# A change to a kernel

A Trainium2 kernel in raw Bass for eight cores. Each change is traced through the code before it is run; then its result is given, and at the end why.

## The inputs

The reference program's inputs, by name, type and shape, before any split over the cores:

~~~text
x: float32 [8, 256, 128]
ctx_1024: float32 [8, 256, 128]
g_xattn: float32 [4]
g_ffn: float32 [4]
L0_xattn_igate_kernel: float32 [384, 4]
L0_xattn_igate_bias: float32 [4]
L0_xattn_fgate_kernel: float32 [384, 4]
L0_xattn_fgate_bias: float32 [4]
L0_xattn_rms_scale: float32 [32]
L0_ffn_router_w: float32 [128, 8]
L0_ffn_w1: float32 [8, 128, 512]
L0_ffn_b1: float32 [8, 512]
L0_ffn_w2: float32 [8, 512, 128]
L0_ffn_b2: float32 [8, 128]
L0_ffn_gamma: float32 [8, 128]
L0_ffn_beta: float32 [8, 128]
L1_xattn_Wq: float32 [128, 128]
L1_xattn_Wk: float32 [128, 128]
L1_xattn_Wv: float32 [128, 128]
L1_ffn_router_w: float32 [32, 128]
L1_ffn_router_bias: float32 [32]
L1_ffn_gate_w: float32 [32, 128, 128]
L1_ffn_up_w: float32 [32, 128, 128]
L1_ffn_down_w: float32 [32, 128, 128]
L1_ffn_sgate_w: float32 [512, 128]
L1_ffn_sup_w: float32 [512, 128]
L1_ffn_sdown_w: float32 [128, 512]
L2_xattn_Wq: float32 [128, 128]
L2_xattn_Wkv: float32 [16, 128]
L2_xattn_Wc: float32 [128, 128]
L2_ffn_q_w: float32 [128, 128]
L2_ffn_q_b: float32 [128]
L2_ffn_k_w: float32 [128, 64]
L2_ffn_k_b: float32 [64]
L2_ffn_v_w: float32 [128, 64]
L2_ffn_v_b: float32 [64]
L2_ffn_o_w: float32 [128, 128]
L2_ffn_o_b: float32 [128]
L2_ffn_router_w: float32 [128, 8]
L2_ffn_router_b: float32 [8]
L2_ffn_w1: float32 [8, 128, 256]
L2_ffn_b1: float32 [8, 256]
L2_ffn_w2: float32 [8, 256, 128]
L2_ffn_b2: float32 [8, 128]
L3_xattn_Wq: float32 [128, 128]
L3_xattn_bq: float32 [128]
L3_xattn_Wk: float32 [128, 128]
L3_xattn_bk: float32 [128]
L3_xattn_Wv: float32 [128, 128]
L3_xattn_bv: float32 [128]
L3_ffn_gate_w: float32 [8, 128]
L3_ffn_lb_bias: float32 [8]
L3_ffn_w1: float32 [8, 128, 128]
L3_ffn_w2: float32 [8, 128, 128]
L3_ffn_cfc: float32 [128, 128]
L3_ffn_cproj: float32 [128, 128]
~~~

## The kernel

This version passes the check below. Parts that the changes do not touch are left out, as marked.

~~~python
from contextlib import ExitStack
import numpy as np
import concourse.bass as bass
from concourse import mybir
F32 = mybir.dt.float32
F16 = mybir.dt.float16
BF16 = mybir.dt.bfloat16
U32 = mybir.dt.uint32
ALU = mybir.AluOpType
ACT = mybir.ActivationFunctionType
X_AXIS = mybir.AxisListType.X
CORES = 8
P = 128
N, D = 256, 128
T = N // P
NHEAD = 16
BLK = 32
HG = P // BLK
GROUPS = NHEAD // HG
NEG = -1e30
BIG = 3e38
LN_EPS = 1e-5
SHIFT = 1024.0
W_SCALE = 64.0
WARM = (0, 8, 9, 8, 7, 2, 8, 12)
WARM_TURNED = (0, 3, 2, 3, 2, 2, 2, 3)
WARM_OUT = (4, 1)
WARM_UP = 8
PIECE = 1024
RING = 4
class Steps:
    def __init__(self, sem):
        self.sem, self.n = sem, 0
    def inc(self, ins):
        ins.then_inc(self.sem, 1)
        self.n += 1
    def link(self, eng, ins):
        ins.then_inc(self.sem, 1)
        self.n += 1
        eng.wait_ge(self.sem, self.n)
# ... lines 41 to 56 left out
def ln_std(nc, k, act, i):
    for t in range(T):
        act.wait_ge(k.ln_var, T * i + t + 1)
        nc.scalar.activation(k.std[:, t:t + 1], k.mv[:, t, 1:2], ACT.Sqrt, bias=k.ln_eps[:, 0:1]).then_inc(k.ln_std, 1)
def turned(k, i, t):
    return k.ps[:, (7, 6 if i else 4)[t], 0:P]
def warm_up(nc, k, products, bank=5):
    for _ in range(products):
        nc.tensor.matmul(k.ps[:, bank, :], k.shift_zeros[:, 0:P], k.shift_zeros[:, :], start=True, stop=True)
def ln_tensor(nc, k, pe, i, prep=(), after=None):
    for p in prep:
        p.tensor(pe)
    if after is not None:
        pe.wait_ge(after, 8)
    if WARM[i]:
        warm_up(nc, k, WARM[i])
    for t in range(T):
        pe.wait_ge(k.ln_xn, T * i + t + 1)
        nc.tensor.transpose(turned(k, i, t), k.xn[:, t, :], k.ident).then_inc(k.ln_tp, 1)
    if WARM_TURNED[i]:
        warm_up(nc, k, WARM_TURNED[i])
def ln_scalar(nc, k, act, i, prep=()):
    for p in prep:
        p.scalar(act)
    if i:
        ln_std(nc, k, act, i)
    for t in range(T):
        act.wait_ge(k.ln_tp, T * i + t + 1)
        nc.scalar.activation(k.xnT[:, t * P:(t + 1) * P], turned(k, i, t), ACT.Copy).then_inc(k.ln_T, 1)
class Loads:
    def __init__(self, nc, k):
        self.k = k
        self.s = {n: k.sem("in_" + n) for n in ("x", "early", "ctx", "first", "first_rows", "consts", "l0f_aux", "l0f_dn", "l1x", "l1f_dn", "l2x",
                                                "l2m", "l3x", "l2f_dn", "l3f_dn")}
        self.s_piece = [k.sem(f"in_piece{i}") for i in range(RING)]
        self.s_hi, self.s_lo = k.sem("piece_hi"), k.sem("piece_lo")
        self.pieces = []
        for tag in ("l0f", "l1f", "l2f", "l3f"):
            cols = k.d[tag + "_up"].shape[1]
            for a in range(0, cols, PIECE):
                self.pieces.append((tag, a, min(PIECE, cols - a), k.up_at[tag] + a))
        self.first = {tag: [p[0] for p in self.pieces].index(tag) for tag in ("l0f", "l1f", "l2f", "l3f")}
    def whole(self, nc, sp, name, dst, src):
        sp.dma_start(dst[:, :], src).then_inc(self.s[name], 16)
    def piece(self, nc, sp, p):
        tag, a, n, _ = self.pieces[p]
        if p >= RING:
            sp.wait_ge(self.s_lo, p - RING + 1)
        sp.dma_start(self.k.ring[:, p % RING, 0:n], self.k.d[tag + "_up"][:, a:a + n]).then_inc(self.s_piece[p % RING], 16)
    def make_hi(self, nc, act, p, part=0, parts=1, scale=True):
        _, _, n, at = self.pieces[p]
        if part == 0:
            act.wait_ge(self.s_piece[p % RING], 16 * (p // RING + 1))
        a, b = n * part // parts, n * (part + 1) // parts
        piece = self.k.ring[:, p % RING, a:b]
        ins = nc.scalar.activation(self.k.w_hi[:, at + a:at + b], piece, ACT.Copy, scale=W_SCALE)
        if scale:
            ins = nc.scalar.activation(piece, piece, ACT.Copy, scale=W_SCALE)
        if part == parts - 1:
            ins.then_inc(self.s_hi, 1)
    def make_lo(self, nc, pool, p, part=0, parts=1):
        _, _, n, at = self.pieces[p]
        if part == 0:
            pool.wait_ge(self.s_hi, p + 1)
        a, b = n * part // parts, n * (part + 1) // parts
        ins = nc.gpsimd.tensor_tensor(self.k.w_lo[:, at + a:at + b], self.k.ring[:, p % RING, a:b], self.k.w_hi[:, at + a:at + b],
                                      ALU.subtract)
        if part == parts - 1:
            ins.then_inc(self.s_lo, 1)
    def scale_lo(self, nc, dve, p):
        _, _, n, at = self.pieces[p]
        dve.wait_ge(self.s_hi, p + 1)
        nc.vector.scalar_tensor_tensor(self.k.w_lo[:, at:at + n], self.k.ring[:, p % RING, 0:n], W_SCALE, self.k.w_hi[:, at:at + n],
                                       ALU.mult, ALU.subtract).then_inc(self.s_lo, 1)
    def need(self, pe, tag, col):
        pe.wait_ge(self.s_lo, self.first[tag] + col // PIECE + 1)
# ... lines 133 to 162 left out
def mlstm(nc, k, prep):
    NH, HD = 4, 32
    W3 = N + P
    SCALE = float(1.0 / np.sqrt(HD))
# ... lines 167 to 186 left out
    L = k.loads
# ... lines 188 to 190 left out
    def tensor(pe):
# ... lines 192 to 205 left out
        def scores(r):
            hs = slice(HD * r, HD * (r + 1))
            st = k.ps[:, r, :]
            nc.tensor.matmul(st[:, 0:N], k.ctxT[hs, 0:P], k.xnT[hs, :], start=True, stop=True)
            nc.tensor.matmul(st[:, N:W3], k.ctxT[hs, P:N], k.xnT[hs, P:N], start=True, stop=True).then_inc(s_st, 1)
        def mask(r):
            nc.tensor.matmul(lg_bank(r)[:, 0:W3], k.identb[:, :], k.cmask[:, :], start=True, stop=False, skip_group_check=True)
        def log_decay(r):
            lg = lg_bank(r)
            sel = k.head_row[:, r * P:(r + 1) * P]
            nc.tensor.matmul(lg[:, 0:N], sel, rows, start=False, stop=False, skip_group_check=True)
            nc.tensor.matmul(lg[:, N:W3], sel, rows[:, P:N], start=False, stop=True, skip_group_check=True).then_inc(s_lg, 1)
        def weigh(r):
            pe.wait_ge(s_c, r + 1)
            c = cT[r % 2]
            nc.tensor.matmul(out[:, 0, r, :], c[:, 0:P], Vm[:, 0, r, :], start=True, stop=True)
            nc.tensor.matmul(out[:, 1, r, :], c[:, P:N], Vm[:, 0, r, :], start=True, stop=False)
            nc.tensor.matmul(out[:, 1, r, :], c[:, N:W3], Vm[:, 1, r, :], start=False, stop=True).then_inc(s_o, 1)
        def turn(i, src):
            for t in range(T):
                at = NH * (2 * i + t)
                ins = nc.tensor.transpose(cols_psum[:, at:at + NH], src[:, t * P:(t + 1) * P], k.ident[0:NH, 0:NH])
            ins.then_inc(s_tp, 1)
# ... lines 229 to 235 left out
        mask(2)
        turn(0, a_)
        pe.wait_ge(L.s["first_rows"], 16)
        pe.wait_ge(s_ntop, 1)
# ... lines 240 to 243 left out
        pe.wait_ge(s_cols, 1)
        turn(1, em)
        pe.wait_ge(s_v, 1)
        for r in range(NH):
            weigh(r)
            if r:
                warm_up(nc, k, 1, 4 + r)
# ... lines 251 to 289 left out
    def pool(pool):
        pool.wait_ge(L.s["ctx"], 16)
        nc.gpsimd.tensor_copy(Vm[:, :, :, 0:HD], k.ctx[:, :, :].rearrange("p t (h e) -> p t h e", h=NH)).then_inc(s_v, 1)
# ... lines 293 to 351 left out
class Feed:
    def __init__(self, nc, k, tag, ln, E, K, kind, router, bias=None, guard=None):
        self.nc, self.k, self.tag, self.ln, self.E, self.K, self.kind = nc, k, tag, ln, E, K, kind
        self.router, self.bias, self.guard = router, bias, guard
        self.s_xh, self.s_xl, self.s_logits, self.s_arg, self.s_exp, self.s_G = k.feed_sems
        self.at = ("l0f", "l1f", "l2f", "l3f").index(tag) + 1
        E, K = self.E, self.K
        cut = lambda at, n: k.misc[:, at:at + T * n].rearrange("p (t e) -> p t e", t=T)
        self.pick, self.left = cut(0, E + 8), cut(96, E + 8)
        self.raw, self.ex, self.mask, self.pm = [cut(192 + 64 * i, E) for i in range(4)]
        self.top, self.one = cut(448, 8), k.misc[:, 464:464 + T]
        self.logits = k.ps[:, 7, N:N + T * E].rearrange("p (t e) -> p t e", t=T)
    def inputs_scalar(self, act, prep=()):
        nc, k = self.nc, self.k
        for p in prep:
            p.scalar(act)
        ln_std(nc, k, act, self.ln)
        self.turned_scalar(act)
    def turned_scalar(self, act):
        nc, k = self.nc, self.k
        for t in range(T):
            act.wait_ge(k.ln_tp, T * self.ln + t + 1)
            nc.scalar.activation(k.xh[:, t * P:(t + 1) * P], turned(k, self.ln, t), ACT.Copy).then_inc(self.s_xh, 1)
            nc.scalar.activation(k.xnT[:, t * P:(t + 1) * P], turned(k, self.ln, t), ACT.Copy).then_inc(k.ln_T, 1)
        nc.scalar.preload_act_table_set("gelu_and_others" if self.kind == "softmax_top" else "exp_and_others")
    def inputs_vector(self, dve):
        k = self.k
        for t in range(T):
            dve.wait_ge(k.ln_T, T * self.ln + t + 1)
            cols = slice(t * P, (t + 1) * P)
            self.nc.vector.tensor_tensor(k.xl[:, cols], k.xnT[:, cols], k.xh[:, cols], ALU.subtract).then_inc(self.s_xl, 1)
    def logits_tensor(self, pe, ready, count):
        nc, k = self.nc, self.k
        pe.wait_ge(ready, count)
        for t in range(T):
            ins = nc.tensor.matmul(self.logits[:, t, :], k.xnT[:, t * P:(t + 1) * P], self.router, start=True, stop=True)
        ins.then_inc(self.s_logits, 1)
    def exp_scalar(self, act):
        act.wait_ge(self.s_arg, self.at)
        if self.kind == "softmax_top":
            self.nc.scalar.activation(self.ex, self.ex, ACT.Tanh).then_inc(self.s_exp, 1)
        elif self.kind == "sigmoid":
            self.nc.scalar.activation(self.ex, self.raw, ACT.Exp, scale=-1.0).then_inc(self.s_exp, 1)
        else:
            self.nc.scalar.activation(self.ex, self.ex, ACT.Exp).then_inc(self.s_exp, 1)
    def pads_vector(self, dve):
        self.nc.vector.memset(self.pick[:, :, self.E:], BIG)
# ... lines 399 to 423 left out
    def weigh_vector(self, dve, midway=None, scale=1.0):
# ... lines 425 to 442 left out
        else:
            st.link(dve, nc.vector.tensor_tensor(pm, ex, self.mask, ALU.mult))
        if midway is not None:
            midway()
        st.link(dve, nc.vector.tensor_reduce(one, pm, X_AXIS, ALU.add))
        if self.guard is not None:
            st.link(dve, nc.vector.tensor_scalar(one, one, self.guard[1], None, self.guard[0]))
        st.link(dve, nc.vector.reciprocal(one, one))
        nc.vector.scalar_tensor_tensor(k.G[:, :, 0:E], pm, scale, by_token, ALU.mult, ALU.mult).then_inc(self.s_G, 1)
        dve.wait_ge(self.s_G, self.at)
    def up(self, pe, out, col):
        nc, k = self.nc, self.k
        at = k.up_at[self.tag] + col
        for n, (w, x) in enumerate(((k.w_hi, k.xh), (k.w_lo, k.xh), (k.w_hi, k.xl))):
            ins = nc.tensor.matmul(out, w[:, at:at + P], x[:, :], start=(n == 0), stop=(n == 2))
        return ins
def normed_experts(nc, k, ln, prep=(), packs=()):
# ... lines 460 to 463 left out
    H = [k.P32[:, i, :].rearrange("p (f n) -> p f n", f=NF) for i in range(R)]
# ... lines 465 to 474 left out
    bank = lambda e, b: k.ps[:, b, 0:N]
# ... lines 476 to 482 left out
        def downs(e):
            pe.wait_ge(s_act, NF * (e + 1))
            if e == 0:
                pe.wait_ge(L.s["l0f_dn"], 16)
            if e >= R:
                pe.wait_ge(s_R, e - R + 1)
            for t in range(T):
                for b in range(NF):
                    w2 = k.dn[tag][:, (e * NF + b) * P:(e * NF + b + 1) * P]
                    ins = nc.tensor.matmul(down(e)[:, t, :], H[e % R][:, b, t * P:(t + 1) * P], w2, start=(b == 0), stop=(b == NF - 1))
            ins.then_inc(s_dn, 1)
# ... lines 494 to 512 left out
    def guard(act, e):
        act.wait_ge(s_var, e + 1)
        nc.scalar.activation(frs[e % 2], fmv[e % 2][:, :, 1], ACT.Identity, bias=k.norm_eps).then_inc(s_std, 1)
    def scalar(act):
# ... lines 517 to 521 left out
        for e in range(E):
            if e >= R:
                act.wait_ge(s_dn, e - R + 1)
            for b in range(NF):
                i = e * NF + b
                act.wait_ge(s_up, i + 1)
                nc.scalar.activation(H[e % R][:, b, :], k.ps[:, b, 0:N], ACT.Gelu, bias=b1[:, i:i + 1],
                                     scale=1.0 / W_SCALE).then_inc(s_act, 1)
                if i % 2 and 1 <= e < 7:
                    L.make_hi(nc, act, 4 + (e - 1) // 2, (i // 2 - 2) % 4, 4)
            if e >= 2:
# ... lines 533 to 543 left out
        def residual(e):
            if e >= R:
                pool.wait_ge(s_R, e - R + 1)
            nc.gpsimd.tensor_tensor(xb[e % 2], k.xn[:, :, :], b2[:, e * D:(e + 1) * D].unsqueeze(1).to_broadcast([P, T, D]),
                                    ALU.add).then_inc(s_xb, 1)
# ... lines 549 to 585 left out
        def weighted(e):
            if e < E - 1:
                dve.wait_ge(s_fw, e + 1)
            else:
                dve.wait_ge(s_std, E)
                st.link(dve, nc.vector.reciprocal(frs[1], frs[1]))
                st.link(dve, nc.vector.tensor_tensor(fw[1], frs[1], k.G[:, :, e:e + 1].rearrange("p t e -> p (t e)"), ALU.mult))
            for t in range(T):
                ins = nc.vector.scalar_tensor_tensor(k.x[:, t, :], Z[e % 2][:, t, :], fw[e % 2][:, t:t + 1], k.x[:, t, :], ALU.mult, ALU.add)
            st.link(dve, ins)
# ... lines 596 to 604 left out
class Gated:
    LAG = 2
# ... lines 607 to 620 left out
    def cols(self, u):
        return N * (2 if self.kind == "gelu" else len(self.units[u]))
    def banks(self, u):
        es = self.units[u]
        if self.kind == "swiglu":
            at = 2 * (u % self.ring)
            return [(at, [2 * e for e in es]), (at + 1, [2 * e + 1 for e in es])]
        return [(u % 4, [2 * es[0], 2 * es[0] + 1] if self.kind == "gelu" else es)]
    def sums(self, u):
        es = self.units[u]
        if self.kind == "gelu":
            return [[(2 * es[0] + i, i) for i in range(2)]]
        if u in self.shared:
            return [[(e, i) for i, e in enumerate(es)]]
        return [[(e, i)] for i, e in enumerate(es)]
    def steps(self):
        return range(len(self.units) + self.LAG)
    def tensor(self, pe):
# ... lines 639 to 642 left out
        for s in self.steps():
            if s < U:
                self.ups(pe, s)
            if s >= self.LAG:
                self.down(pe, s - self.LAG)
            if self.b2 is not None and s == self.LAG:
                self.turn_gates(pe)
            if self.b2 is not None and s == self.LAG + 1:
                pe.wait_ge(self.s_GT, 1)
                for t in range(T):
# ... lines 653 to 672 left out
    def shared_experts(self):
        return [e for u in self.shared for e in self.units[u]]
# ... lines 675 to 683 left out
        for bank, blocks in banks:
# ... lines 685 to 687 left out
    def turn_gates(self, pe):
        nc, k, f = self.nc, self.k, self.f
        pe.wait_ge(f.s_G, f.at)
        for t in range(T):
            ins = nc.tensor.transpose(k.ps[0:8, 5, t * P:(t + 1) * P], k.G[:, t, 0:8], k.ident)
        ins.then_inc(self.s_Gtp, 1)
    def scalar(self, act):
# ... lines 695 to 697 left out
        for s in self.steps():
            if s < U:
# ... lines 700 to 708 left out
                else:
                    if s >= 2:
                        act.wait_ge(self.s_raw, s - 1)
                    nc.scalar.activation(self.sg[s % 2][:, 0:n], k.ps[:, bank, 0:n],
                                         ACT.Silu if self.kind == "swiglu" else ACT.Relu, scale=1.0 / W_SCALE).then_inc(self.s_act, 1)
            if self.b2 is not None and s == self.LAG + 1:
                act.wait_ge(self.s_Gtp, 1)
                nc.scalar.activation(k.GTf[0:8, :], k.ps[0:8, 5, 0:N], ACT.Copy).then_inc(self.s_GT, 1)
# ... lines 717 to 720 left out
    def pool(self, pool):
        if self.late is not None:
            pool.wait_ge(self.f.s_G, self.f.at)
            self.k.loads.make_lo(self.nc, pool, self.late)
        for _, p in self.make:
            self.k.loads.make_lo(self.nc, pool, p)
    def hidden(self, dve, u):
        nc, k, n = self.nc, self.k, self.cols(u)
        dve.wait_ge(self.s_act, u + 1)
        dve.wait_ge(self.s_up, len(self.banks(0)) * (u + 1))
        if u >= self.RAW:
            dve.wait_ge(self.s_dn, u - self.RAW + 1)
        nc.vector.scalar_tensor_tensor(self.raw[u % self.RAW][:, 0:n], k.ps[:, self.banks(u)[-1][0], 0:n], 1.0 / W_SCALE,
                                       self.sg[u % 2][:, 0:n], ALU.mult, ALU.mult).then_inc(self.s_raw, 1)
    def add(self, dve, u):
# ... lines 736 to 738 left out
        for n, blocks in enumerate(self.sums(u)):
            g = blocks[0][0] // 2 if self.kind == "gelu" else blocks[0][0] - len(self.shared_experts())
            for t in range(T):
                gate = self.scale if u in self.shared else k.G[:, t, g:g + 1]
                ins = nc.vector.scalar_tensor_tensor(k.x[:, t, :], self.y(u)[:, n * N + t * P:n * N + (t + 1) * P], gate, k.x[:, t, :],
                                                     ALU.mult, ALU.add)
                if last and n == len(self.sums(u)) - 1 and self.done is not None:
                    ins.then_inc(self.done, 1)
            if last and n == len(self.sums(u)) - 1:
                if self.done is None:
                    st.link(dve, ins)
# ... lines 750 to 754 left out
    def vector(self, dve):
# ... lines 756 to 769 left out
        for s in self.steps():
            if early <= s < U and self.kind != "gelu":
                self.hidden(dve, s)
            if self.b2 is not None and s == U - 1:
                dve.wait_ge(self.s_b2, 1)
                st.link(dve, nc.vector.tensor_tensor(k.x[:, :, :], k.x[:, :, :], k.ps[:, 7, 0:N].rearrange("p (t d) -> p t d", t=T),
# ... lines 776 to 779 left out
    def tensor(pe):
        ln_tensor(nc, k, pe, ln, prep)
        g.tensor(pe)
    def scalar(act):
        g.f.inputs_scalar(act, prep)
        g.scalar(act)
    def pool(pool):
        g.pool(pool)
    def vector(dve):
        ln_vector(nc, k, dve, ln, prep)
        g.f.pads_vector(dve)
        g.f.inputs_vector(dve)
        g.vector(dve)
    return dict(tensor=tensor, scalar=scalar, gpsimd=pool, vector=vector)
def values_psum(k, a, bank, t):
    return k.ps[:, bank, t * P:t * P + NHEAD * a.dv].rearrange("p (h e) -> p h e", e=a.dv)
def values_copy(nc, k, a, bank):
    for t in range(T):
        ins = nc.scalar.activation(a.V[:, t, :, 0:a.dv], values_psum(k, a, bank, t), ACT.Copy)
    return ins
class ContextKeys:
    def __init__(self, nc, k, a, part, bank, place=None):
        self.nc, self.k, self.a, self.part, self.bank = nc, k, a, part, bank
        self.place = part if place is None else place
        self.s_p, self.s_hi, self.s_packed = a.key_sems[:3]
        self.groups = [(g, k.ps[:, bank, c:c + N]) for g, c in ((2 * part, 0), (2 * part + 1, N))] if part < 2 else None
    def tensor(self, pe):
# ... lines 807 to 811 left out
        else:
            for t in range(T):
                out = k.ps[:, self.bank, t * P:(t + 1) * P]
                ins = nc.tensor.matmul(out, k.ctxT[:, t * P:(t + 1) * P], a.w["v"], start=True, stop=a.bias_v is None)
                if a.bias_v is not None:
                    ins = nc.tensor.matmul(out, k.ones[0:1, :], a.bias_v[0:1, :], start=False, stop=True)
        ins.then_inc(self.s_p, 1)
    def scalar(self, act):
        nc, k, a = self.nc, self.k, self.a
        act.wait_ge(self.s_p, self.place + 1)
        if self.groups:
            if a.bias is not None:
                act.wait_ge(a.s_sb, 1)
            if self.part:
# ... lines 826 to 835 left out
    def vector(self, dve):
        nc, k, a = self.nc, self.k, self.a
        if not self.groups:
            return
        dve.wait_ge(self.s_hi, self.place + 1)
        if a.after is not None:
            dve.wait_ge(a.after.s_place, a.PLACED)
        for g, kk in self.groups:
# ... lines 844 to 847 left out
                ins = nc.vector.scalar_tensor_tensor(a.K[:, g, :], kk, a.bias[:, 4 + g:5 + g], hi, ALU.add, ALU.add)
        ins.then_inc(self.s_packed, 1)
class ContextChoice:
    def __init__(self, nc, k, a, biased, banks):
        self.nc, self.k, self.a, self.biased, self.banks = nc, k, a, biased, banks
        self.s_p, self.s_hi = k.sem("choice_projected"), k.sem("choice_hi")
        self.kv = k.ps[:, banks[1], 0:T * 16].rearrange("p (t e) -> p t e", t=T)
    def tensor(self, pe):
        nc, k, a = self.nc, self.k, self.a
        pe.wait_ge(k.loads.s[a.in_sem], 16)
        for t in range(T):
            nc.tensor.matmul(self.kv[:, t, :], k.ctxT[:, t * P:(t + 1) * P], a.w["kv"], start=True, stop=True)
        nc.tensor.matmul(k.ps[:, self.banks[0], 0:N], a.w["full"], k.ctxT[:, :], start=True, stop=True).then_inc(self.s_p, 1)
    def spread(self, part):
        return self.k.Kc[:, :, :].rearrange("p t (j r) -> p t j r", j=HG)[:, :, :, 2 + 8 * part:10 + 8 * part]
    def keys(self):
        return self.kv[:, :, 0:8].unsqueeze(2).to_broadcast([P, T, HG, 8])
    def scalar(self, act):
        nc, k = self.nc, self.k
        act.wait_ge(k.s_fill, 3)
        act.wait_ge(self.s_p, 1)
        for part in (0, 2):
            nc.scalar.activation(self.spread(part), self.keys(), ACT.Copy)
        nc.scalar.activation(k.Vc[:, :, 0, :], self.kv[:, :, 8:16], ACT.Copy).then_inc(self.s_hi, 1)
        nc.scalar.activation(k.choice[:, :], k.ps[:, self.banks[0], 0:N], ACT.Copy).then_inc(self.s_hi, 1)
    def vector(self, dve):
        nc, k = self.nc, self.k
        dve.wait_ge(self.s_hi, 1)
        nc.vector.tensor_tensor(self.spread(1), self.keys(), self.spread(0), ALU.subtract)
        nc.vector.tensor_tensor(k.Vc[:, :, 1, :], self.kv[:, :, 8:16], k.Vc[:, :, 0, :], ALU.subtract)
        for a in self.biased:
            dve.wait_ge(k.loads.s[a.in_sem], 16)
            nc.vector.tensor_scalar(a.signed[:, 0:4], a.bias[:, 0:4], a.sign_q, None, ALU.mult)
            nc.vector.tensor_scalar(a.signed[:, 4:8], a.bias[:, 4:8], a.sign_k, k.shift_rows, ALU.mult, ALU.add).then_inc(a.s_sb, 1)
class Attention:
    PLACED = 16 * NHEAD
    UNITS = 2 * GROUPS
    def __init__(self, nc, k, n, tag, ln, kd, dv, scale, w, K, V, in_sem, keys, bias=None, bias_v=None, done=None):
        self.done, self.after, self.split = done, None, None
        self.nc, self.k, self.n, self.tag, self.ln, self.kd, self.dv, self.scale = nc, k, n, tag, ln, kd, dv, scale
        self.w, self.K, self.V, self.in_sem, self.keys, self.bias, self.bias_v = w, K, V, in_sem, keys, bias, bias_v
        self.own, self.mqa = keys == "own", keys == "chosen"
        self.sign_q, self.sign_k = [k.signs[:, c:c + 1] for c in ((0, 1) if kd == 8 else (2, 3))]
        (self.s_pj, self.s_hi, self.s_prep, self.s_mx, self.s_rd, self.s_nm, self.s_mt, self.s_qa, self.s_st, self.s_ex,
         self.s_pv, self.s_ot, self.s_otp) = k.attention_sems
        self.b_pj = self.b_hi = self.b_prep = self.b_nm = self.b_mt = self.b_qa = self.b_pv = self.b_ot = GROUPS * n
        self.b_mx = self.b_rd = NHEAD * n
        self.b_st = self.b_ex = self.UNITS * n
        if bias is not None:
            self.s_sb, self.signed = k.sem(f"{tag}_signed_bias"), k.signed[:, 8 * (n % 2):8 * (n % 2) + 8]
        if keys == "ctx":
            self.key_sems = [k.sem(f"{tag}_keys_{n}") for n in ("projected", "hi", "packed", "placed")]
            self.s_place = self.key_sems[3]
        if self.own:
            self.s_v, self.s_vc = [k.sem(f"{tag}_values{x}") for x in ("", "_copied")]
        if self.mqa:
            self.select_sems()
        self.OT = [k.ps[:, 6 + g % 2, 0:N] for g in range(GROUPS)]
        self.OS = [k.PL_f32[:, g * N:(g + 1) * N] for g in range(GROUPS)]
        self.O = k.ps[:, 2:4, :].rearrange("p t (h e) -> p t h e", h=NHEAD)
        self.MT = [k.ps[:, b, N:N + P].bitcast(F16) for b in (6, 6, 7, 6)]
        self.mx = k.small[:, 0:16].rearrange("p (r t j) -> p r t j", r=2, t=T)
        self.rs = k.small[:, 16:16 + T * NHEAD].rearrange("p (t h) -> p t h", t=T)
        self.attn = k.attn[:, :, 0:NHEAD * dv].rearrange("p t (h e) -> p t h e", h=NHEAD)
    def head(self, j):
        return slice(BLK * j, BLK * (j + 1))
    def place_keys(self, nc, sp):
        k = self.k
        sp.wait_ge(k.s_fill, 3)
        for g in range(GROUPS):
            sp.wait_ge(self.key_sems[2], g // 2 + 1)
            for j in range(HG):
                sp.dma_start(k.KZ[self.head(j), g, j, :], self.K[self.head(j), g, :]).then_inc(self.s_place, 16)
    def rows(self, j):
        return self.head(j) if self.own else slice(0, P)
    def head_keys(self, g, j):
        return self.K[self.head(j), g, :] if self.own else self.k.KZ[:, 0 if self.mqa else g, j, :]
    def q_psum(self, g):
        return self.k.ps[:, (7, 5, 4, 7)[g], 0:N]
    def k_psum(self, g):
        return self.k.ps[:, (7, 5, 4, 7)[g], N:2 * N]
    def proj(self, pe, g):
        nc, k = self.nc, self.k
        if g == 3:
            pe.wait_ge(self.s_prep, self.b_prep + 1)
            if self.own:
                pe.wait_ge(self.s_vc, 1)
        ins = nc.tensor.matmul(self.q_psum(g), self.w["q"][:, g * P:(g + 1) * P], k.xnT[:, :], start=True, stop=True)
        if self.own:
            ins = nc.tensor.matmul(self.k_psum(g), self.w["k"][:, g * P:(g + 1) * P], k.xnT[:, :], start=True, stop=True)
        ins.then_inc(self.s_pj, 1)
    def own_values(self, pe):
        nc, k, nv = self.nc, self.k, NHEAD * self.dv
        pe.wait_ge(self.s_prep, self.b_prep + 1)
        for t in range(T):
            out = k.ps[:, 7, t * P:t * P + nv]
            nc.tensor.matmul(out, k.xnT[:, t * P:(t + 1) * P], self.w["v"][:, 0:nv], start=True, stop=False)
            ins = nc.tensor.matmul(out, k.ones[0:1, :], self.bias_v[0:1, 0:nv], start=False, stop=True)
        ins.then_inc(self.s_v, 1)
    def max_scores(self, pe, g, js):
        nc, k = self.nc, self.k
        pe.wait_ge(self.s_prep, self.b_prep + g + 1)
        if self.keys == "ctx" and g == 0 and js[0] == 0:
            pe.wait_ge(self.s_place, self.PLACED)
        for j in js:
            if 4 * g + j >= 2:
                pe.wait_ge(self.s_rd, self.b_rd + 4 * g + j - 1)
            for t in range(T):
                ins = nc.tensor.matmul(k.ps[:, j % 2, t * N:(t + 1) * N], k.Qs[self.rows(j), g, t * P:(t + 1) * P],
                                       self.head_keys(g, j), start=True, stop=True)
            ins.then_inc(self.s_mx, 1)
    def turn(self, pe, g):
        nc, k = self.nc, self.k
        pe.wait_ge(self.s_nm, self.b_nm + g + 1)
        if g:
            pe.wait_ge(self.s_qa, self.b_qa + g)
        if g == 3:
            pe.wait_ge(self.s_ot, self.b_ot + 1)
        for t in range(T):
            ins = nc.tensor.transpose(self.MT[g][:, t * P:(t + 1) * P], k.NM[:, g % 2, t, :], k.identh[:, :])
        ins.then_inc(self.s_mt, 1)
    def scores_T(self, pe, u):
        nc, k, g, hc = self.nc, self.k, u // 2, u % 2
        if hc == 0:
            pe.wait_ge(self.s_qa, self.b_qa + g + 1)
        if g:
            pe.wait_ge(self.s_ex, self.b_ex + u - 1)
        elif hc == 1:
            pe.wait_ge(self.s_prep, self.b_prep + 3)
        for t in range(T):
            for j in (2 * hc, 2 * hc + 1):
                ins = nc.tensor.matmul(k.ps[:, 2 + j, t * N:(t + 1) * N], self.head_keys(g, j)[:, t * P:(t + 1) * P],
                                       k.Qaug[self.rows(j), g % 2, :], start=True, stop=True)
        ins.then_inc(self.s_st, 1)
    def weigh(self, pe, g):
        nc, k = self.nc, self.k
        pe.wait_ge(self.s_ex, self.b_ex + 2 * g + 2)
        if g >= 2:
            pe.wait_ge(self.s_ot, self.b_ot + g - 1)
        at = 2 * (g % 2)
        probs = k.P32[:, at:at + 2, :].rearrange("p u (j s q) -> p (u j) s q", j=2, s=T)
        for s in range(T):
            for j in range(HG):
                ins = nc.tensor.matmul(self.OT[g][self.head(j), :], self.V[:, s, 0 if self.mqa else HG * g + j, :], probs[:, j, s, :],
                                       start=(s == 0), stop=(s == T - 1))
        ins.then_inc(self.s_pv, 1)
    def turn_out(self, pe, g):
        nc, k = self.nc, self.k
        pe.wait_ge(self.s_ot, self.b_ot + g + 1)
        for t in range(T):
            ins = nc.tensor.transpose(k.ps[:, 2 + t, g * P:(g + 1) * P], self.OS[g][:, t * P:(t + 1) * P], k.ident)
        if g == GROUPS - 1:
            ins.then_inc(self.s_otp, 1)
    def tensor(self, pe):
        nc, k = self.nc, self.k
        pe.wait_ge(self.k.loads.s[self.in_sem], 16)
        pe.wait_ge(self.k.s_identh, 1)
        pe.wait_ge(self.k.ln_T, T * (self.ln + 1))
        if self.own:
            pe.wait_ge(self.k.s_fill, 4)
        if self.mqa:
            self.score_context(pe)
        for g in range(2 if self.keys == "ctx" else 3):
            self.proj(pe, g)
        if self.mqa:
            self.choose(pe)
        self.max_scores(pe, 0, (0, 1))
        if self.keys == "ctx":
            self.proj(pe, 2)
        self.max_scores(pe, 0, (2, 3))
        if self.own:
            self.own_values(pe)
        else:
            self.proj(pe, 3)
        self.max_scores(pe, 1, (0, 1))
        for u in range(self.UNITS):
            g, hc = u // 2, u % 2
            if hc == 0:
                self.turn(pe, g)
                if 0 < g < GROUPS - 1:
                    self.max_scores(pe, g + 1, (2,))
            self.scores_T(pe, u)
            if self.own and u == 0:
                self.proj(pe, 3)
            if hc == 0 and g + 1 < GROUPS:
                self.max_scores(pe, g + 1, (3,) if g else (2, 3))
            if hc == 1 and g >= 1:
                self.weigh(pe, g - 1)
            if hc == 1 and g + 2 < GROUPS:
                self.max_scores(pe, g + 2, (0, 1))
        pe.wait_ge(self.s_ex, self.b_ex + self.UNITS - 1)
        for g in range(GROUPS - 2):
            self.turn_out(pe, g)
        self.weigh(pe, GROUPS - 1)
        for g in (GROUPS - 2, GROUPS - 1):
            self.turn_out(pe, g)
    def proj_hi(self, act, g):
        nc, k = self.nc, self.k
        act.wait_ge(self.s_pj, self.b_pj + g + 1)
        if self.bias is not None and g == 0:
            act.wait_ge(self.s_sb, 1)
        if self.bias is None:
            ins = nc.scalar.activation(k.hi[:, g, :], self.q_psum(g), ACT.Copy)
        else:
            ins = nc.scalar.activation(k.hi[:, g, :], self.q_psum(g), ACT.Identity, bias=self.signed[:, g:g + 1], scale=self.sign_q)
        if self.own:
            if g >= 2:
                act.wait_ge(self.s_prep, self.b_prep + g - 1)
            ins = nc.scalar.activation(k.hi[:, 4 + g % 2, :], self.k_psum(g), ACT.Identity, bias=self.signed[:, 4 + g:5 + g], scale=self.sign_k)
        ins.then_inc(self.s_hi, 1)
    def scalar(self, act):
        nc, k = self.nc, self.k
        for g in range(2 if self.keys == "ctx" else 3):
            self.proj_hi(act, g)
        nc.scalar.preload_act_table_set("exp_and_others")
        if self.mqa:
            self.choice_scalar(act)
        if self.own:
            act.wait_ge(self.s_v, 1)
            values_copy(nc, k, self, 7).then_inc(self.s_vc, 1)
        for g in range(2 if self.keys == "ctx" else 3, GROUPS):
            if not (self.own and g == 3):
                self.proj_hi(act, g)
        for u in range(self.UNITS):
            act.wait_ge(self.s_st, self.b_st + u + 1)
            if u >= 4:
                act.wait_ge(self.s_pv, self.b_pv + u // 2 - 1)
            hc = u % 2
            s = k.ps[:, 2 + 2 * hc:4 + 2 * hc, :].rearrange("p a b -> p (a b)")
            nc.scalar.activation(k.P32[:, u % 4, :], s, ACT.Exp, scale=self.scale).then_inc(self.s_ex, 1)
            if self.split is not None and u < 4:
                k.loads.make_hi(nc, act, self.split, u, 4)
            if self.own and u == 1:
                self.proj_hi(act, 3)
            if u in (3, 5):
                self.copy_out(act, u // 2 - 1)
        self.copy_out(act, 2)
        self.copy_out(act, 3)
        nc.scalar.preload_act_table_set("sqrt_and_others")
    def copy_out(self, act, g):
        act.wait_ge(self.s_pv, self.b_pv + g + 1)
        self.nc.scalar.activation(self.OS[g], self.OT[g], ACT.Copy).then_inc(self.s_ot, 1)
    def pack(self, dve, g):
        nc, k = self.nc, self.k
        dve.wait_ge(self.s_hi, self.b_hi + g + 1)
        if self.bias is None:
            ins = nc.vector.scalar_tensor_tensor(k.Qs[:, g, :], k.hi[:, g, :], self.sign_q, self.q_psum(g), ALU.mult, ALU.add)
        else:
            ins = nc.vector.scalar_tensor_tensor(k.Qs[:, g, :], self.q_psum(g), self.bias[:, g:g + 1], k.hi[:, g, :], ALU.add, ALU.add)
        if self.own:
            ins = nc.vector.scalar_tensor_tensor(self.K[:, g, :], self.k_psum(g), self.bias[:, 4 + g:5 + g],
                                                 k.hi[:, 4 + g % 2, :], ALU.add, ALU.add)
        if self.mqa and g == 0:
            for j in range(2, HG):
                ins = nc.vector.tensor_copy(k.KZ[self.head(j), 0, j, :], self.chosen_keys[self.head(j), :])
        ins.then_inc(self.s_prep, 1)
    def maxima(self, dve, g, js):
        nc, k = self.nc, self.k
        for j in js:
            dve.wait_ge(self.s_mx, self.b_mx + 4 * g + j + 1)
            nc.vector.tensor_reduce(self.mx[:, g % 2, :, j], k.ps[:, j % 2, :].rearrange("p (t n) -> p t n", t=T), X_AXIS,
                                    ALU.max).then_inc(self.s_rd, 1)
    def shifts(self, dve, g):
        nc, k, st = self.nc, self.k, self.k.dve_steps
        dve.wait_ge(self.s_rd, self.b_rd + 4 * g + 4)
        if g >= 2:
            dve.wait_ge(self.s_mt, self.b_mt + g - 1)
        nm = k.NM[:, g % 2, :, :].rearrange("p t (j r) -> p t j r", r=BLK)
        mx = self.mx[:, g % 2, :, :]
        st.link(dve, nc.vector.tensor_scalar(nm[:, :, :, 0], mx, -1.0 / SHIFT, None, ALU.mult))
        nc.vector.scalar_tensor_tensor(nm[:, :, :, 1], mx, -1.0 / SHIFT, nm[:, :, :, 0], ALU.mult, ALU.subtract).then_inc(self.s_nm, 1)
    def shift_q(self, dve, g):
        nc, k = self.nc, self.k
        dve.wait_ge(self.s_mt, self.b_mt + g + 1)
        if g >= 2:
            dve.wait_ge(self.s_st, self.b_st + 2 * g - 2)
        nc.vector.tensor_tensor(k.Qaug[:, g % 2, :], self.MT[g], k.Qs[:, g, :], ALU.add).then_inc(self.s_qa, 1)
    def vector(self, dve):
        nc, k, st, dv = self.nc, self.k, self.k.dve_steps, self.dv
        if self.mqa:
            self.choice_vector(dve)
        self.pack(dve, 0)
        if self.own:
            self.maxima(dve, 0, (0, 1))
        self.pack(dve, 1)
        self.maxima(dve, 0, range(2 if self.own else 0, HG))
        for g in range(GROUPS):
            self.shifts(dve, g)
            if g == 0:
                self.pack(dve, 2)
            elif g + 1 < GROUPS:
                self.maxima(dve, g + 1, (0,))
            self.shift_q(dve, g)
            if g == 1 and self.own:
                self.pack(dve, 3)
            if g == 0:
                if not self.own:
                    self.pack(dve, 3)
                self.maxima(dve, 1, range(HG))
            elif g + 1 < GROUPS:
                self.maxima(dve, g + 1, range(1, HG))
        dve.wait_ge(self.s_otp, self.n + 1)
        st.link(dve, nc.vector.reciprocal(self.rs, self.O[:, :, :, dv]))
        ins = nc.vector.tensor_tensor(self.attn, self.O[:, :, :, 0:dv], self.rs.unsqueeze(3).to_broadcast([P, T, NHEAD, dv]), ALU.mult)
        if self.done is not None:
            ins.then_inc(self.done, 1)
        else:
            st.link(dve, ins)
    def select_sems(self):
        k, tag = self.k, self.tag
        self.s_score, self.s_oh, self.s_ohtp, self.s_ohT, self.s_sel, self.s_chosen = [
            k.sem(f"{tag}_{x}") for x in ("context_scores", "onehot", "onehot_tp", "onehot_T", "selected", "chosen")]
        as_f16 = lambda u: k.P32[:, u, 0:N].bitcast(F16)
        self.oh = as_f16(0).rearrange("p (t m) -> p t m", t=T)
        self.ohT = as_f16(1).rearrange("p (m q) -> p m q", m=T)
        self.chosen_keys = k.ps[:, 1, 0:N]
        self.ohTp = k.ps[:, 6, 0:N].bitcast(F16)
    def score_context(self, pe):
        nc, k = self.nc, self.k
        for t in range(T):
            nc.tensor.matmul(k.ps[:, 2 + t, 0:N], k.xnT[:, t * P:(t + 1) * P], k.choice[:, :], start=True, stop=True).then_inc(self.s_score, 1)
    def choose(self, pe):
# ... lines 1170 to 1179 left out
        for t in range(T):
            for m in range(T):
                for i in range(2):
                    ins = nc.tensor.matmul(k.ps[:, 0, t * 8:(t + 1) * 8], self.ohT[:, m, t * P:(t + 1) * P], k.Vc[:, m, i, :],
                                           start=(m == 0 and i == 0), stop=(m == T - 1 and i == 1))
        ins.then_inc(self.s_sel, 1)
        pe.wait_ge(self.s_chosen, 1)
    def choice_scalar(self, act):
        nc, k = self.nc, self.k
        act.wait_ge(self.s_ohtp, 1)
        nc.scalar.activation(k.P32[:, 1, 0:N].bitcast(F16), self.ohTp, ACT.Copy).then_inc(self.s_ohT, 1)
        act.wait_ge(self.s_sel, 1)
        for j in range(2):
            nc.scalar.activation(k.KZ[self.head(j), 0, j, :], self.chosen_keys[self.head(j), :], ACT.Copy)
        act.wait_ge(self.s_sel, 2)
        nc.scalar.activation(self.V[:, :, 0, 0:8], k.ps[:, 0, 0:T * 8].rearrange("p (t e) -> p t e", t=T),
                             ACT.Copy).then_inc(self.s_chosen, 1)
# ... lines 1197 to 1213 left out
def attention_stage(nc, k, a, add, prep=(), pieces=(), after=None):
    def tensor(pe):
        ln_tensor(nc, k, pe, a.ln, prep, after)
        a.tensor(pe)
    def scalar(act):
        ln_scalar(nc, k, act, a.ln, prep)
        a.scalar(act)
    def pool(pool):
        for g in range(GROUPS if pieces else 0):
            pool.wait_ge(a.s_nm, a.b_nm + g + 1)
            for i in range(3 * g, 3 * g + 3):
                k.loads.make_lo(nc, pool, pieces[i // 4], i % 4, 4)
    def vector(dve):
        ln_vector(nc, k, dve, a.ln, prep)
        a.vector(dve)
        k.dve_steps.link(dve, nc.vector.scalar_tensor_tensor(k.x[:, :, :], k.attn[:, :, :], k.tanh_g[:, add:add + 1], k.x[:, :, :],
                                                             ALU.mult, ALU.add))
    return dict(tensor=tensor, scalar=scalar, gpsimd=pool, vector=vector)
def projected_attention_stage(nc, k, a, add, w_out, later, prep=()):
# ... lines 1233 to 1247 left out
    def scalar(act):
        ln_scalar(nc, k, act, a.ln, prep)
        a.scalar(act)
        act.wait_ge(s_tp, 1)
        nc.scalar.activation(k.attnT[:, :], k.ps[:, 0, 0:N], ACT.Copy).then_inc(s_T, 1)
    def pool(pool):
        nc.gpsimd.memset(later.V[:, :, :, later.dv:later.dv + 1], 1.0)
        nc.gpsimd.memset(later.V[:, :, :, later.dv + 1:BLK], 0.0).then_inc(k.s_fill, 1)
    def vector(dve):
        ln_vector(nc, k, dve, a.ln, prep)
        a.vector(dve)
        dve.wait_ge(s_o, 1)
        k.dve_steps.link(dve, nc.vector.scalar_tensor_tensor(k.x[:, :, :], k.ps[:, 1, 0:N].rearrange("p (t d) -> p t d", t=T),
                                                             k.tanh_g[:, add:add + 1], k.x[:, :, :], ALU.mult, ALU.add))
    return dict(tensor=tensor, scalar=scalar, gpsimd=pool, vector=vector)
class Latent:
    def __init__(self, nc, k, a, w_out, b_out):
        self.nc, self.k, self.a, self.w_out, self.b_out = nc, k, a, w_out, b_out
        self.s_at = a.done
        self.s_tp, self.s_T, self.s_o, self.s_out = [k.sem(f"{a.tag}_{n}") for n in ("attn_tp", "attn_T", "projected", "tokens_T")]
        self.rows = NHEAD * a.dv
def latent_stage(nc, k, lat, g, prep=()):
    a, rows = lat.a, lat.rows
    def tensor(pe):
        ln_tensor(nc, k, pe, a.ln, prep)
        a.tensor(pe)
        warm_up(nc, k, WARM_OUT[0])
        pe.wait_ge(lat.s_at, 1)
        for t in range(T):
            ins = nc.tensor.transpose(k.ps[0:rows, 0, t * P:(t + 1) * P], k.attn[:, t, 0:rows], k.ident)
        ins.then_inc(lat.s_tp, 1)
        warm_up(nc, k, WARM_OUT[1])
        pe.wait_ge(lat.s_T, 1)
        nc.tensor.matmul(k.ps[:, 1, 0:N], lat.w_out[0:rows, :], k.attnT[0:rows, :], start=True, stop=True).then_inc(lat.s_o, 1)
        g.tensor(pe)
    def scalar(act):
        ln_scalar(nc, k, act, a.ln, prep)
        a.scalar(act)
        act.wait_ge(lat.s_tp, 1)
        nc.scalar.activation(k.attnT[0:rows, :], k.ps[0:rows, 0, 0:N], ACT.Copy).then_inc(lat.s_T, 1)
        act.wait_ge(lat.s_o, 1)
        nc.scalar.activation(k.xh[:, :], k.ps[:, 1, 0:N], ACT.Identity, bias=lat.b_out).then_inc(g.f.s_xh, T)
        nc.scalar.activation(k.xnT[:, :], k.ps[:, 1, 0:N], ACT.Identity, bias=lat.b_out).then_inc(lat.s_out, 1)
        g.scalar(act)
    def pool(pool):
        g.pool(pool)
    def vector(dve):
        ln_vector(nc, k, dve, a.ln, prep)
        a.vector(dve)
        g.f.pads_vector(dve)
        dve.wait_ge(lat.s_out, 1)
        nc.vector.tensor_tensor(k.xl[:, :], k.xnT[:, :], k.xh[:, :], ALU.subtract).then_inc(g.f.s_xl, T)
        g.vector(dve)
    return dict(tensor=tensor, scalar=scalar, gpsimd=pool, vector=vector)
EARLY = dict(ident=P, gates=8, gate_w=3 * 36, gate_b=2)
FIRST = dict(rms=D, mask=N + P)
FIRST_ROWS = dict(head_row=4 * P)
CONSTS = dict(signs=4, shift=1, iota=N)
# ... lines 1306 to 1310 left out
def views(buf, spec):
    out, at = {}, 0
    for name, width in spec.items():
        out[name] = buf[:, at:at + width]
        at += width
    return out
def program(nc, d, out):
    with ExitStack() as ctx:
        k = Ctx()
        k.d = d
        def sb(name, shape, dt=F32):
            return ctx.enter_context(nc.sbuf_tensor(name, shape, dt))
        k.sem = lambda name: ctx.enter_context(nc.semaphore(name))
        k.x, k.xn, k.ctx, k.attn = [sb(n, [P, T, D]) for n in ("x", "xn", "ctx", "attn")]
        k.xnT, k.ctxT, k.attnT = [sb(n, [P, N]) for n in ("xnT", "ctxT", "attnT")]
        k.xh, k.xl = sb("x_hi", [P, N], F16), sb("x_lo", [P, N], F16)
        k.stats, k.mv, k.std = sb("stats", [P, T, 6]), sb("mv", [P, T, 2]), sb("std", [P, T])
        k.early = sb("early", [P, sum(EARLY.values())])
        k.consts, k.ones = sb("consts", [P, sum(CONSTS.values())]), sb("ones", [1, P])
        k.Qs, k.hi = sb("Qs", [P, GROUPS, N], F16), sb("hi", [P, GROUPS + 2, N], F16)
        k.first = k.hi[:, :, :].rearrange("p g n -> p (g n)").bitcast(F32)[:, 0:sum(FIRST.values())]
        k.first_rows = k.Qs[:, :, :].rearrange("p g n -> p (g n)").bitcast(F32)[:, 0:sum(FIRST_ROWS.values())]
# ... lines 1333 to 1335 left out
        k.signs, k.shift_rows, k.iota = e["signs"], e["shift"], e["iota"]
        k.identh = sb("identh", [P, P], F16)
        packs = dict(l1x=L1X, l2x=L2X, l2m=L2M, l3x=L3X)
        k.w = {n: sb("w_" + n, [P, sum(spec.values())]) for n, spec in packs.items()}
        w = {n: views(k.w[n], spec) for n, spec in packs.items()}
        k.aux = {"l0f": sb("l0f_aux", [P, L0F_AUX])}
        cols = {t: (d[t + "_up"].shape[1], d[t + "_dn"].shape[1]) for t in ("l0f", "l1f", "l2f", "l3f")}
        k.w_hi, k.w_lo = [sb(n, [P, cols["l0f"][0] + cols["l1f"][0]], F16) for n in ("w_hi", "w_lo")]
        downs = sb("w_down", [P, cols["l0f"][1] + cols["l1f"][1]])
        k.up_at, k.dn, at = {}, {}, [0, 0]
# ... lines 1346 to 1352 left out
        k.ring = sb("ring", [P, RING, PIECE])
        k.KZ, context_keys = sb("KZ", [P, GROUPS, HG, N], F16), sb("K", [P, GROUPS, N], F16)
        k.Qaug, k.NM = sb("Qaug", [P, 2, N], F16), sb("NM", [P, 2, T, P], F16)
        k.choice, k.Kc, k.Vc = sb("choice", [P, N]), sb("Kc", [P, T, P], F16), sb("Vc", [P, T, 2, 8], F16)
        V8, V1 = sb("V8", [P, T, NHEAD, BLK]), sb("V1", [P, T, 1, BLK])
        k.P32, k.PH, k.PL = sb("P32", [P, 4, 1024]), sb("PH", [P, 4, 1024], F16), sb("PL", [P, 4, 1024], F16)
        own_keys = k.PL[:, 2:3, :].rearrange("p a (g n) -> p (a g) n", g=GROUPS)
        k.shift_zeros = k.NM[:, :, :, :].rearrange("p r t n -> p (r t n)")
        k.PH_f32, k.PL_f32 = [b[:, :, :].rearrange("p a b -> p (a b)").bitcast(F32) for b in (k.PH, k.PL)]
# ... lines 1362 to 1369 left out
        k.ps = ctx.enter_context(nc.psum_tensor("ps", [P, 8, 512], F32))
# ... lines 1371 to 1374 left out
        k.feed_sems = [k.sem("feed_" + n) for n in ("x_hi", "x_lo", "logits", "exp_arg", "exp", "gates")]
        k.attention_sems = [k.sem("att_" + n) for n in ("proj", "proj_hi", "packed", "max_scores", "maxima", "shifts", "turned",
                                                        "q_shifted", "scores_T", "probs", "weighed", "out_copied", "out_turned")]
        k.loads = Loads(nc, k)
        pairs = lambda a, b: [(e, e + 1) for e in range(a, b, 2)]
        l1, l2, l3 = [k.loads.first[t] for t in ("l1f", "l2f", "l3f")]
        att = [Attention(nc, k, 0, "l1x", 2, 8, 8, float(1 / np.sqrt(8.0)), w["l1x"], context_keys, V8, "l1x", "ctx"),
               Attention(nc, k, 1, "l2x", 4, 8, 8, float(1 / np.sqrt(8.0)), w["l2x"], None, V1, "l2x", "chosen", done=k.sem("l2x_attn")),
               Attention(nc, k, 2, "l2m", 5, 4, 4, 0.5, w["l2m"], own_keys, V4, "l2m", "own", bias=w["l2m"]["bias"],
                         bias_v=w["l2m"]["bias_v"], done=k.sem("l2m_attn")),
               Attention(nc, k, 3, "l3x", 6, 8, 8, float(1 / np.sqrt(128.0)), w["l3x"], context_keys, V8, "l3x", "ctx", bias=w["l3x"]["bias"],
# ... lines 1386 to 1404 left out
        with nc.Block() as block:
            @block.sync
            def _(sp):
                k.loads.sync(nc, sp, att)
                for t in range(T):
                    sp.wait_ge(k.s_done, t + 1)
                    sp.dma_start(out[t * P:(t + 1) * P, :], k.x[:, t, :]).then_inc(k.s_stored, 16)
                sp.wait_ge(k.s_stored, 16 * T)
            @block.tensor
            def _(pe):
                for stage in stages:
                    stage["tensor"](pe)
            @block.scalar
            def _(act):
                for stage in stages:
                    stage["scalar"](act)
            @block.vector
            def _(dve):
                for stage in stages:
                    stage["vector"](dve)
            @block.gpsimd
            def _(pool):
# ... lines 1427 to 1442 left out
                for stage in stages:
                    stage["gpsimd"](pool)
def joined(spec, parts):
    a = np.zeros((P, sum(spec.values())), np.float32)
    at = 0
    for name, width in spec.items():
        part = parts[name]
        a[0:part.shape[0], at:at + width] = part
        at += width
    return a
def layouts(i):
# ... lines 1454 to 1457 left out
    def blocks(a, kd):
        a = f(a).reshape(a.shape[0], -1, kd)
        z = np.zeros(a.shape[:2] + (BLK,), np.float32)
        for r in range(3):
            z[:, :, 2 + r * kd:2 + (r + 1) * kd] = a
        return z.reshape(a.shape[0], -1)
    def bias_cols(q, kk, kd):
        return np.concatenate([blocks(np.asarray(v).reshape(1, -1), kd).reshape(-1, P).T for v in (q, kk)], 1)
# ... lines 1466 to 1480 left out
    o["first"] = joined(FIRST, dict(
        rms=np.repeat(np.tile(f(i["L0_xattn_rms_scale"]), 4).reshape(1, D), P, 0),
# ... lines 1483 to 1515 left out
def kernel(**inputs):
# ... lines 1517 to 1522 left out
    for name, a in {**shared, **{n: a[0] for n, a in tokens.items()}}.items():
        d[name] = nc.dram_tensor(f"in_{name}", a.shape, mybir.dt.from_np(a.dtype), kind="ExternalInput").ap()
    out = nc.dram_tensor("out_x", (N, D), F32, kind="ExternalOutput").ap()
# ... lines 1526 to 1531 left out
~~~

## The check

Each version is built for the chip and then run in the instruction-level simulator with its race detector on. The run must end, and the outputs must be finite and agree with the reference within bounds. A version can fail by a data race, a semaphore race, a deadlock, NaN or inf, wrong values, a read of memory that it has not written, or a refusal by the build. The simulator fills memory that was never written with NaN and refuses most reads of bytes that still belong to an earlier tile.

## Change 1, to the kernel above

~~~diff
--- before.py
+++ after.py
@@ -979,18 +979,19 @@
                 ins = nc.tensor.matmul(k.ps[:, 2 + j, t * N:(t + 1) * N], self.head_keys(g, j)[:, t * P:(t + 1) * P],
                                        k.Qaug[self.rows(j), g % 2, :], start=True, stop=True)
         ins.then_inc(self.s_st, 1)
-    def weigh(self, pe, g):
+    def weigh(self, pe, g, parts=range(T)):
         nc, k = self.nc, self.k
         pe.wait_ge(self.s_ex, self.b_ex + 2 * g + 2)
-        if g >= 2:
+        if g >= 2 and 0 in parts:
             pe.wait_ge(self.s_ot, self.b_ot + g - 1)
         at = 2 * (g % 2)
         probs = k.P32[:, at:at + 2, :].rearrange("p u (j s q) -> p (u j) s q", j=2, s=T)
-        for s in range(T):
+        for s in parts:
             for j in range(HG):
                 ins = nc.tensor.matmul(self.OT[g][self.head(j), :], self.V[:, s, 0 if self.mqa else HG * g + j, :], probs[:, j, s, :],
                                        start=(s == 0), stop=(s == T - 1))
-        ins.then_inc(self.s_pv, 1)
+        if T - 1 in parts:
+            ins.then_inc(self.s_pv, 1)
     def turn_out(self, pe, g):
         nc, k = self.nc, self.k
         pe.wait_ge(self.s_ot, self.b_ot + g + 1)
@@ -1020,21 +1021,25 @@
         else:
             self.proj(pe, 3)
         self.max_scores(pe, 1, (0, 1))
-        for u in range(self.UNITS):
-            g, hc = u // 2, u % 2
-            if hc == 0:
-                self.turn(pe, g)
-                if 0 < g < GROUPS - 1:
-                    self.max_scores(pe, g + 1, (2,))
-            self.scores_T(pe, u)
-            if self.own and u == 0:
+        for g in range(GROUPS):
+            self.turn(pe, g)
+            if g == 1 and not self.own:
+                self.weigh(pe, 0, (0,))
+            if g == 2:
+                self.weigh(pe, 0, range(T) if self.own else (1,))
+            if 0 < g < GROUPS - 1:
+                self.max_scores(pe, g + 1, (2,))
+            self.scores_T(pe, 2 * g)
+            if self.own and g == 0:
                 self.proj(pe, 3)
-            if hc == 0 and g + 1 < GROUPS:
+            if g + 1 < GROUPS:
                 self.max_scores(pe, g + 1, (3,) if g else (2, 3))
-            if hc == 1 and g >= 1:
-                self.weigh(pe, g - 1)
-            if hc == 1 and g + 2 < GROUPS:
+            if g == 2:
+                self.weigh(pe, 1)
+            self.scores_T(pe, 2 * g + 1)
+            if g + 2 < GROUPS:
                 self.max_scores(pe, g + 2, (0, 1))
+        self.weigh(pe, GROUPS - 2)
         pe.wait_ge(self.s_ex, self.b_ex + self.UNITS - 1)
         for g in range(GROUPS - 2):
             self.turn_out(pe, g)
~~~

### Trace

1. The diff, hunk by hunk.
- `weigh` gains `parts=range(T)`. The `s_ot` wait is taken only if 0 is in `parts`, the loop over `s` runs over `parts`, and the `s_pv` increment is made only if T-1 = 1 is in `parts`. It touches OT banks 6 and 7, P32, V, `s_ex`, `s_ot` and `s_pv`.
- The unit loop in `tensor` becomes a loop over g. For ctx and chosen keys, `weigh(0)` is split: s=0 after `turn(1)`, s=1 after `turn(2)`. For own keys all of it comes after `turn(2)`. `weigh(1)` moves ahead of `scores_T(5)`. `weigh(2)` follows the loop.

2. TensorE order for l1x (n=0, keys "ctx"), before:
- turn0, sT0, max(1,(2,3)), sT1, max(2,(0,1)), turn1, max(2,2), sT2, max(2,3), sT3, weigh0, max(3,(0,1)), turn2, max(3,2), sT4, max(3,3), sT5, weigh1, turn3, sT6, sT7, weigh2.

After:
- turn0, sT0, max(1,(2,3)), sT1, max(2,(0,1)), turn1, weigh0[s=0], max(2,2), sT2, max(2,3), sT3, max(3,(0,1)), turn2, weigh0[s=1], max(3,2), sT4, max(3,3), weigh1, sT5, turn3, sT6, sT7, weigh2.

The max and score calls keep their relative order.

3. Does the `s_pv` count still hold? `weigh(0,(0,))` increments nothing, since 1 is not in `(0,)`. `weigh(0,(1,))` gives 1, `weigh(1)` gives 2, `weigh(2)` gives 3 and `weigh(3)` gives 4. With own keys, `range(T)` contains both and gives 1. The total stays 4 per attention, so the bases `GROUPS * n` agree. The `s_ot` wait skipped when 0 is absent matters only for g >= 2, and every such call uses all parts. Counts close.

4. Is there a deadlock?
- ScalarE: exp u=3 needs st 4 (sT3), then `copy_out(0)` needs pv 1. That comes from weigh0[s=1], behind turn2.
- turn2 waits nm 3 and qa 2. `shifts(2)` needs rd 12, from max(2,3), which is issued earlier, and mt 1. `shift_q(1)` needs mt 2 from turn1. Neither needs pv or ScalarE's copy_out.
- sT4 waits ex 3, and exp u=4 waits pv 1. `weigh(1)` waits ex 4, that is exp u=3, whose scores are issued. sT5 waits ex 4.
- `copy_out(1)` follows exp u=5 and waits pv 2, already issued before sT5. turn3 waits ot 1. sT6 waits ex 5 and sT7 waits ex 6, and neither exponential needs more than pv 1. Exp u=6 waits pv 2, exp u=7 waits pv 2. weigh2 waits ex 6 and ot 1.
- For own keys, `pack(3)` needs proj 3 at g=0 and the ScalarE step after u=1, both before turn2.

No cycle appears.

5. P32 reuse. weigh0 reads slots 0 and 1 (`at = 0`), written by exp u=0 and 1. `wait_ge(self.s_ex, ... 2)` covers both for s=0 as well as s=1. Exp u=4 overwrites slot 0 after pv 1, which follows the s=1 half. weigh1 reads slots 2 and 3 after ex 4. Exp u=6 overwrites slot 2 after pv 2. Closed.

6. Does the split accumulation in OT[0] survive? s=0 has start=True in bank 6, one 32-partition quadrant per j. Between the halves TensorE writes banks 0 and 1 (max), 2 to 5 (scores) and MT[2], whose bank in `(6, 6, 7, 6)` is 7. Nothing with a start flag or a transpose enters bank 6, so the bits set by s=0 stay and s=1 adds. Closed by the MT list.

7. Bank 7 and `weigh(1)`. OT[1] is bank 7, MT[2] is bank 7 too. `shift_q(2)` on VectorE reads MT[2]. weigh1 comes after `scores_T(4)`, which has hc=0 and does `pe.wait_ge(self.s_qa, self.b_qa + g + 1)` with g=2, so qa 3 has been seen and the read is finished. `q_psum(3)` in bank 7 is read by `pack(3)`, which VectorE runs before `shift_q(1)` in the ctx and chosen cases, and straight after it for own keys. qa 3 is later than either. Closed.

8. Bank 6 and the new `weigh(0, (0,))`. turn1 writes `MT[1] = k.ps[:, 6, N:N+P]` and increments `s_mt` to 2. VectorE then runs
`tensor_tensor(k.Qaug[:, g % 2, :], self.MT[g], k.Qs[:, g, :], ALU.add).then_inc(self.s_qa, 1)` with g=1: a read of bank 6 on all 128 partitions.
TensorE's next instructions after turn1 are the four matmuls of s=0 into `OT[0] = k.ps[:, 6, 0:N]`, over quadrants 0 to 3 of the same bank. What holds them until the read is done? The only waits are:
- in `turn(1)`: `s_nm` 2 and `s_qa` b+1, the latter for `shift_q(0)`;
- in `weigh`: `s_ex` b+2, for exp u=1. The `s_ot` wait is off for g=0.

Exp u=1 depends on sT1 and st 2, and on nothing at or after `shift_q(1)`. The wait for qa 2 is in `scores_T(2)`, now issued after these matmuls. In the old order weigh0 stood behind sT2 and sT3 and so behind qa 2. The edge is lost.

9. Could another path order the two? `shift_q(1)` waits `s_mt` 2, raised by turn1's last transpose, so it can only start after that transpose. The s=0 matmuls directly follow that transpose on TensorE and are not awaited by VectorE at that point. VectorE may still be in `maxima(2,(0,))` when they run, or start its read as they write. No semaphore path leads from the read to the write, or from the write to the read.

10. Are disjoint columns enough? Columns 256:384 are read and 0:256 are written, so the bytes do not overlap. The Trainium skill's page on PSUM states that a TensorE write beside a VectorE read in the same bank and quadrant raises `PSUM_COLLISION` even at disjoint columns, and that the guard must be by bank × quadrant. The kernel treats it so: `if g == 3: pe.wait_ge(self.s_ot, self.b_ot + 1)` in `turn` protects columns 256:384 of bank 6 against `copy_out(0)` reading columns 0:256, which no byte overlap would require. The suspicion therefore stands as a bank conflict.

11. Do the values suffer otherwise? start=True clears bits, not the data of MT[1], so a serial execution gives the right sum. The own case puts weigh0 after turn2, with `s_qa` b+2 awaited in `turn(2)` (g=2), so bank 6 is free there and MT[2] is in bank 7. Only l1x, l2x and l3x have the fault, l1x first.

12. Remaining bank 6 uses. turn3 waits ot 1, and weigh2 stands after sT6 with qa 4, so MT[3] has been read. weigh3 waits ot 2 for bank 7. The final wait and the `turn_out` calls are unchanged. No new operand shape or buffer appears, so the build has no new ground for refusal.

13. Weighing. Semaphore counts, P32 reuse, the accumulation group and progress all close. One fault remains: in l1x, the s=0 matmuls into bank 6 are unordered with VectorE's read of MT[1] in bank 6, on all four quadrants. The missing order holds on every schedule, and the two accesses become ready at nearly the same moment. The forecast is a PSUM bank conflict reported as a data race, met first in attention 0.

Verdict before the run: it fails with a data race (chance of passing: 6 in 100).

### Result

The version failed with a data race.

~~~text
PsumBankConflict: PSUM bank conflict (core 0): DVE READ(ps) and the earlier PE WRITE(ps) both use PSUM bank 6, partitions 0-31, and nothing orders them: the earlier instruction is PE instruction #299 and engine DVE is only synchronized with PE instructions through #298.
Prior Instruction I-556 :  PE Matmult wait:S[att_probs]>=2 out=[dt.float32@ps_set+3072:[[4096, 32], [1, 256]]] in=[dt.float32@P32_set:[[4096, 128], [1, 256]], dt.float32@V8_set:[[1024, 128], [1, 32]]] start_tensor_calc=True stop_tensor_calc=False tile_size=(128, 32) tile_position=(0, 0) 
Current Instruction I-2785 : DVE TensorTensor wait:S[att_turned]>=2 out=[dt.float16@Qaug_set+256:[[512, 128], [1, 256]]] in=[dt.float16@ps_set+6656:[[8192, 128], [1, 256]], dt.float16@Qs_set+256:[[1024, 128], [1, 256]]] op=AluOpType.add  update:S[att_q_shifted]++1
~~~

## Trying a fix

Step 8 found it: PE #299 (I-556) is `weigh(0, (0,))` writing `OT[0]`, and DVE I-2785 is `shift_q(1)` reading `MT[1]`, both in bank 6. `att_turned` at 2 orders DVE only through #298. PE must see `s_qa` at `b_qa + 2` before the early half; waiting there keeps the split and leaves other banks alone.

~~~diff
--- before.py
+++ after.py
@@ -1025,4 +1025,5 @@
             self.turn(pe, g)
             if g == 1 and not self.own:
+                pe.wait_ge(self.s_qa, self.b_qa + 2)
                 self.weigh(pe, 0, (0,))
             if g == 2:
~~~

The second `s_qa` increment comes from `shift_q(1)`, so its read of bank 6 ends before the first half writes. The new wait could block progress, but `shift_q(1)` needs only `turn(1)` and, ahead of it on VectorE, `maxima(2, (0,))`, whose scores are issued before `turn(1)`. No count changes. `weigh(1)` in bank 7 already stands behind the third `s_qa` increment. A hidden fault in a left-out line is the remaining, small risk. Chance of passing: 93 in 100.

The patched version passed the check.

The pass confirms that the count is reached and that no conflict is left in the simulator; the patched version was not run on a chip. The patch cures the fault: the first half of `weigh(0)` now starts after `shift_q(1)`. It keeps the split. The half itself must not overlap that read; `max_scores(2, (2,))` behind it, which writes bank 0, could have and now no longer can. Own keys take no early half and need no mend.

## Why change 1 failed

The deciding rule is the Trainium skill's on PSUM: two engines must be kept apart per bank × quadrant, even at disjoint columns. Before the change, weigh 0 stood behind `scores_T(2)`, whose `s_qa` wait protected the read. The skill records an error status and wrong reads on trn2, so a run on the chip can go wrong when the accesses overlap in time; no chip run of this kernel is shown.

The trace in hindsight. The forecast was right. Steps 8 and 10 decided it and hold: the first finds the lost order, the second supplies the bank rule. The result names partitions 0-31, the first of the four quadrants that step 8 lists; it does not report on the other three. Steps 4 to 7 and 12 closed progress, P32 reuse, the split sum and bank 7; the patched version keeps the split order and passes, which agrees with them for the simulator. No second fault showed.

To carry over. When matmuls are moved earlier on TensorE, list every other engine's pending access, read or write, to the same PSUM bank and quadrant, at other columns too, and find the wait that now has to precede the write; here the `s_qa` wait sat in a call the matmuls had overtaken.
